# A change to a kernel

A Trainium2 kernel in raw Bass. Each change is traced through the code before it is run; then its result is given, and at the end why.

## The inputs

From the reference program:

~~~python
kernel_name = 'mk_perceiver_d2_seqx_r4_3e1d93'
~~~

The reference program's inputs, by name, type and shape:

~~~text
x: float32 [2, 64, 1024]
ctx_4096: float32 [2, 1024, 1024]
L0_xattn_x1_scale: float32 [1]
L0_xattn_x1_zp: float32 [1]
L0_xattn_x2_scale: float32 [1]
L0_xattn_x2_zp: float32 [1]
L0_attn_W_in: float32 [4096, 1024]
L0_attn_conv_w: float32 [2048, 4]
L0_attn_conv_b: float32 [2048]
L0_attn_Wx: float32 [96, 2048]
L0_attn_dt_ln_w: float32 [64]
L0_attn_b_ln_w: float32 [16]
L0_attn_c_ln_w: float32 [16]
L0_attn_Wdt: float32 [2048, 64]
L0_attn_dt_bias: float32 [2048]
L0_attn_A: float32 [2048, 16]
L0_attn_D_param: float32 [2048]
L0_attn_W_out: float32 [1024, 2048]
L0_ffn_W_base: float32 [1024, 1024]
L0_ffn_b_base: float32 [1024]
L0_ffn_W_router: float32 [8, 1024]
L0_ffn_A: float32 [8, 16, 1024]
L0_ffn_B: float32 [8, 1024, 16]
L1_xattn_Wq: float32 [1024, 1024]
L1_xattn_bq: float32 [1024]
L1_xattn_Wk: float32 [1024, 1024]
L1_xattn_bk: float32 [1024]
L1_attn_Wq: float32 [1024, 1024]
L1_attn_Wk: float32 [1024, 256]
L1_attn_Wv: float32 [1024, 256]
L1_attn_Wo: float32 [1024, 1024]
L1_ffn_up: float32 [16, 64, 256]
L1_ffn_down: float32 [16, 256, 64]
L1_ffn_perm: int32 [1024]
~~~

## The kernel

This version passes the check below. Parts that the changes do not touch are left out, as marked.

~~~python
from contextlib import ExitStack
import concourse.bass as bass
from concourse import mybir
ALU = mybir.AluOpType
ACT = mybir.ActivationFunctionType
AX = mybir.AxisListType.X
F32 = mybir.dt.float32
BF16 = mybir.dt.bfloat16
F32R = mybir.dt.float32r
I32 = mybir.dt.int32
U8 = mybir.dt.uint8
P = 128
B, L = 2, 64
D = 1024
KT = D // P
UK = 4
UN = 512
UNIT = UK * UN
SPARE = 2
SLOTS = 7
LN_EPS = 1e-5
DI = 2048
DT = DI // P
NS = 16
R = 64
CK = 4
NB = 2 * DI // UN
SSM = R + 2 * NS
RMS_EPS = 1e-6
GD = UN // P
NG = DT // GD
HN = NS // 2
STEPS = 2 * DT
SUMS = 6
DIRECT = 1
DVE_TIMES_C = (5, 11, 18, 24)
STATES = 4
Z_AT = (2, 6)
DU_AT = (4, 10, 16)
GATE_AT = (8, 13, 19, 30)
GATE_TILE_AT = (2, 4, 6, 8, 10, 12, 14, 16, 18, 20, 21, 22, 24, 25, 26, 27)
GATE_HALF = 2
NE, RANK = 8, 16
LORA_SCALE = 2.0
XSCALE = 1.0 / 32.0
H, HKV, DH = 32, 8, 32
GQ = H // HKV
ASCALE = float(DH) ** -0.5
MH, MD, MM = 16, 64, 256
QMID = 128.0
# ... lines 51 to 64 left out
def perceiver(nc, dram, out):
    units = unit_list()
    first = {}
# ... lines 68 to 71 left out
    with ExitStack() as stack:
        def sb(name, shape, dtype=F32):
            return stack.enter_context(nc.sbuf_tensor(name, shape, dtype))
        def sem(name):
            return stack.enter_context(nc.semaphore(name))
# ... lines 77 to 79 left out
        hT = sb("hT", [P, KT, P])
        ident = sb("ident", [P, P])
        small = sb("small", [P, 640])
        with nc.sbuf_tensor("arena_halves", [P, 24576], F32R) as arena_r:
            pass
        arena = sb("arena", [P, 24576])
        with nc.sbuf_tensor("rounded", [P, 4 * DI], F32R) as rounded:
            pass
        plain = sb("plain", [P, 4 * DI])
        split = sb("split", [P, 2, KT, P], F32R)
        psum = stack.enter_context(nc.psum_tensor("psum", [P, 8, 512], F32))
        def carve(tile, start, *dims):
            size = 1
            for d in dims:
                size *= d
            ap = tile[:, start:start + size]
            if len(dims) == 2:
                ap = ap.rearrange("p (a b) -> p a b", a=dims[0])
            if len(dims) == 3:
                ap = ap.rearrange("p (a b c) -> p a b c", a=dims[0], b=dims[1])
            return ap
# ... lines 101 to 145 left out
        codes_junk = carve(arena, 9216, D)
        ctx_code = arena[:, 13408:13408 + UNIT // 2].bitcast(U8).rearrange("p (s n) -> p s n", s=2)
        q1_code = arena[:, 14432:14432 + D // 4].bitcast(U8)
        uT = arena[:, 0:DT * B * (L + 3)].rearrange("p (k b t) -> p k b t", k=DT, b=B)
        zbuf = carve(arena, 0, NG, UN)
        uc = carve(arena, 2144, DT, P)
        delta = carve(arena, 4192, DT, P)
        sg = carve(arena, 6240, DT, P)
        cwide = carve(arena, 8288, NS * P)
        dA = carve(arena, 10336, 3, HN * P)
        state = [plain[:, 3 * HN * P:4 * HN * P]] + [carve(arena, 13408 + HN * P * i, HN * P) for i in range(STATES - 1)]
        cdiag = carve(arena, 23296, NS, L)
        ident2 = carve(arena, 24320, L)
        proj = carve(arena, 16480, 3, UN)
        tanh = carve(arena, 18016, 2, UN)
        wxT = carve(arena, 19040, DT, SSM)
        wdtT = carve(arena, 20576, DI)
        a_par = carve(arena, 22624, DT, NS)
        ssm = carve(arena, 22880, SSM)
        rms_junk = carve(arena, 22976, R)
        dtT = carve(arena, 23040, P)
        half_ones = carve(arena, 23168, P)
        bdiag = plain[:, 0:NS * L].rearrange("p (n t) -> p n t", n=NS)
        du = plain[:, NS * L:NS * L + DI]
        sg_high = carve(arena_r, 4192 - UN, DT, P)
        sg_low = carve(arena_r, 6240, DT, P)
        unit_halves = [ap.rearrange("p (a k n) -> p a k n", a=2, k=UK) for ap in (
            rounded[:, 2 * UNIT:4 * UNIT], rounded[:, 0:2 * UNIT], arena_r[:, 11392:11392 + 2 * UNIT])]
        w_ar = carve(arena, 0, KT, NE * RANK + NE)
        lora_b = carve(arena, 1088, D)
        bk = carve(arena, 19040, D)
        b_base = arena[0:1, 20576:20576 + D]
        ones_row = arena[0:1, 2112:2112 + P]
        bq = carve(arena, 21600, D)
        lora_g = carve(arena, 23296, NE, RANK)
        lora_gT = carve(arena, 23424, P)
        above = carve(arena, 23552, NE, NE)
        ties = carve(arena, 23616, NE, NE)
        ring_more = carve(arena, 7168, UNIT)
        ring_spare = carve(arena, 11392, SPARE, UNIT)
        xq = carve(arena, 0, D)
        xq_split = carve(arena_r, 4096, 2, KT * P).rearrange("p a (k t) -> p a k t", k=KT)
        xk = carve(arena, 2048, D)
        xkT = carve(arena, 3072, KT, P)
        prob = carve(arena, 4096, D)
        probT = carve(arena, 5120, KT, P)
        junk = carve(arena, 1024, D)
        rope_c = carve(arena, 0, D)
        rope_s = carve(arena, 1024, D)
        qrot = carve(arena, 2048, D)
        krot = carve(arena, 3072, HKV * DH)
        krep = carve(arena, 3328, HKV, GQ, DH)
        aqT = carve(arena, 4352, KT, P)
# ... lines 199 to 227 left out
        const_ready = sem("const_ready")
        stats_ready = sem("stats_ready")
        var_ready = sem("var_ready")
        rstd_ready = sem("rstd_ready")
        h_ready = sem("h_ready")
        hT_psum = sem("hT_psum")
        hT_lo = sem("hT_lo")
        hT_hi = sem("hT_hi")
        hs_high = sem("hs_high")
        hs_low = sem("hs_low")
        hT_sum = sem("hT_sum")
        x_ready = sem("x_ready")
        dve_step = sem("dve_step")
        act_step = sem("act_step")
        scales_ready = sem("scales_ready")
        ctx_scaled = sem("ctx_scaled")
        q1_ready = sem("q1_ready")
        qneg_ready = sem("qneg_ready")
        q_step = sem("q_step")
        q_summed = sem("q_summed")
        x_offset = sem("x_offset")
        q1_psum = sem("q1_psum")
        q1T_ready = sem("q1T_ready")
        q_done = sem("q_done")
        edge_zero = sem("edge_zero")
        conv_halved = sem("conv_halved")
        first_tap = sem("first_tap")
        proj_psum = sem("proj_psum")
        proj_sb = sem("proj_sb")
        projT_psum = sem("projT_psum")
        projT_read = sem("projT_read")
        conv_half = sem("conv_half")
        tanh_ready = sem("tanh_ready")
        gated = sem("gated")
        ssm_psum = sem("ssm_psum")
        ssm_sum = sem("ssm_sum")
        ssm_inv = sem("ssm_inv")
        ssm_normed = sem("ssm_normed")
        dtT_psum = sem("dtT_psum")
        dtT_ready = sem("dtT_ready")
        z_psum = sem("z_psum")
        z_abs = sem("z_abs")
        z_exp = sem("z_exp")
        softlog = sem("softlog")
        delta_ready = sem("delta_ready")
        du_ready = sem("du_ready")
        duT_psum = sem("duT_psum")
        du_copied = sem("du_copied")
        bdiag_ready = sem("bdiag_ready")
# ... lines 277 to 347 left out
        g_hi = sem("g_hi")
        up_psum = sem("up_psum")
        hidden_ready = sem("hidden_ready")
        down_psum = sem("down_psum")
        o_high = sem("o_high")
        o_low = sem("o_low")
        placed = sem("placed")
        y_ready = sem("y_ready")
        last_use = [(ctx_scaled, n + 1 + n // 7) for n in range(8)]
        middle = 0
        split_units = []
        split_done = []
        def uses(*signals, split=False):
            nonlocal middle
            for signal in signals:
                if signal is None:
                    middle += 1
                    signal = (unit_used, middle)
                if split:
                    split_units.append(len(last_use))
                    split_done.append(signal)
                    signal = (unit_low, len(split_done))
                last_use.append(signal)
        for j in range(NB):
            uses(None, (proj_psum, j + 1))
        uses(None, None)
        uses(None, None)
        for nh in range(2):
            uses(None, (y_psum, nh + 1), split=True)
        uses(None, None, None, None, split=True)
        uses(None, (xq_psum, 1), None, (xq_psum, 2), split=True)
        uses(None, None, (xk_psum, 1), (xk_psum, 2), split=True)
        for signal in (score_psum, xatt_psum):
            for pair in range(2):
                uses(None)
                last_use.append(last_use[-1])
            uses((signal, 1), (signal, 1), (signal, 2), (signal, 2))
        uses(None, (kv_psum, 1), split=True)
        uses(None, (aq_psum, 1), None, (aq_psum, 2), split=True)
        uses(None, None, (ao_psum, 1), (ao_psum, 2), split=True)
        more = first["x_wq"] + 1
        spare = range(first["ctx_again"], first["ctx_again"] + SPARE)
        before_spare = split_done[sum(n < spare[0] for n in split_units) - 1]
        turns = []
        slot_of = []
        for n in range(len(units)):
            if n in spare:
                slot_of.append(SLOTS + 1 + spare.index(n))
            else:
                turns.append(n % SLOTS if n < more else SLOTS if n == more else turns[-SLOTS - 1])
                slot_of.append(turns[-1])
        def place(n):
            if slot_of[n] > SLOTS:
                return ring_spare[:, slot_of[n] - SLOTS - 1, :]
            return ring_more if slot_of[n] == SLOTS else ring[:, slot_of[n], :]
        def before(n):
            return max(m for m in range(n) if slot_of[m] == slot_of[n])
        def slot(n):
            return place(n).rearrange("p (k n) -> p k n", k=UK)
        def arrived(eng, n):
            if n in spare:
                eng.wait_ge(unit_in[SLOTS + 1], 16 * SPARE)
            else:
                eng.wait_ge(unit_in[slot_of[n]], 16 * slot_of[:n + 1].count(slot_of[n]))
        def code_parts(n):
            return (slice(0, UNIT // 2), slice(UNIT // 2, UNIT)) if n == 7 else (slice(0, UNIT),)
        def proj_bank(j):
            return j % 3 if j <= NG else 4
        def turn_bank(j):
            return 3 + j % 2 if j < NG else 5
        def z_bank(g):
            return 6 + g if g < 2 else 5
        def input_bank(s, b):
            return 2 * (s % 2) + b
        def rows_of(b):
            return slice(L * b, L * b + L)
        def wide(ap, count):
            n = ap.shape[1]
            return ap.rearrange("p (u n) -> p u n", u=1).to_broadcast([P, count, n])
        def along(ap, count):
            n = ap.shape[1]
            return ap.rearrange("p (n u) -> p n u", u=1).to_broadcast([P, n, count])
# ... lines 430 to 456 left out
        def _(pool):
# ... lines 458 to 465 left out
            def rstd_of(n):
                pool.wait_ge(var_ready, n + 1)
                pool.tensor_tensor(rstd, var_eps, minus_half[:, 0:1], ALU.pow).then_inc(rstd_ready, 1)
# ... lines 469 to 475 left out
            def q(ins):
                q_steps[0] += 1
                ins.then_inc(q_step, 1)
                pool.wait_ge(q_step, q_steps[0])
# ... lines 480 to 494 left out
            def time_by_u(g):
                pool.wait_ge(delta_ready, g + 1)
                v = slice(GD * g, GD * g + GD)
                pool.tensor_tensor(zbuf[:, g, :].rearrange("p (k t) -> p k t", k=GD), delta[:, v, :], uc[:, v, :],
                                   ALU.mult).then_inc(du_ready, 1)
            def states(s):
                return state[s % STATES].rearrange("p (b q) -> p b q", b=B)
            products = 0
            for s in range(STEPS - DIRECT):
                if s in DVE_TIMES_C:
                    pool.wait_ge(dve_prod, DVE_TIMES_C.index(s) + 1)
                else:
                    pool.wait_ge(scan_done, s + 1)
                    if s < 2:
# ... lines 509 to 533 left out
            for r in range(GQ):
                pool.wait_ge(hmax_ready, r + 1)
                v = aprob[:, r, :, :]
                pool.tensor_tensor(v, v, along(hmax[:, r, :], L), ALU.subtract).then_inc(as_ready, 1)
            rstd_of(5)
        @block.scalar
        def _(act):
            steps = [0]
            def step(ins):
                steps[0] += 1
                ins.then_inc(act_step, 1)
                act.wait_ge(act_step, steps[0])
            act.dma_start(quant, dram["quant"].to_broadcast([P, 4])).then_inc(quant_in, 16)
            act.dma_start(tri, dram["tri"]).then_inc(tri_in, 16)
            act.wait_ge(const_ready, 3)
            step(act.activation(const_warm, const_warm, ACT.Identity))
            act.wait_ge(scales_ready, 1)
            for n in range(8):
                if n == 2:
                    act.wait_ge(q1_ready, 1)
                    act.activation(codes_junk, h[:, :], ACT.Copy, accum_out=q_sum).then_inc(q_summed, 1)
                arrived(act, n)
                if n >= 2:
                    act.wait_ge(ctx_coded, n - 1)
                for cols in code_parts(n):
                    act.activation(ctx_code[:, n % 2, cols], ring[:, slot_of[n], cols], ACT.Identity, bias=quant[:, 3:4],
                                   scale=qrec[:, 1:2]).then_inc(ctx_scaled, 1)
            def left_high(turned, count):
                for half in range(2):
                    act.wait_ge(turned, count + half - 1)
                    v = slice(4 * half, 4 * half + 4)
                    act.activation(split[:, 0, v, :], psum[:, 6 + half, :], ACT.Copy).then_inc(hs_high, 1)
            act.wait_ge(hT_psum, 1)
            act.activation(hT[:, 0:4, :], psum[:, 6, :], ACT.Copy).then_inc(hT_lo, 1)
            def proj_copy(j):
                act.wait_ge(proj_psum, j + 1)
                if j >= 3:
                    act.wait_ge(projT_psum, j - 2)
                act.activation(proj[:, j % 3, :], psum[:, proj_bank(j), :], ACT.Copy).then_inc(proj_sb, 1)
            def half_tanh(n):
                act.wait_ge(conv_half, n + 1)
                if n >= 2:
                    act.wait_ge(gated, n - 1)
                v = uc[:, GD * n:GD * n + GD, :].rearrange("p k t -> p (k t)")
                act.activation(tanh[:, n % 2, :], v, ACT.Tanh).then_inc(tanh_ready, 1)
            def gate_tanh(q):
                act.wait_ge(projT_psum, NG + q + 1)
                act.wait_ge(gated, NG + q - 1)
                act.activation(tanh[:, q % 2, :], psum[:, turn_bank(NG + q), :], ACT.Tanh, scale=0.5).then_inc(tanh_ready, 1)
            def softplus_exp(g):
                act.wait_ge(z_psum, g + 1)
                v = delta[:, GD * g:GD * g + GD, :]
                act.activation(v, psum[:, z_bank(g), :].rearrange("p (k t) -> p k t", k=GD), ACT.Abs).then_inc(z_abs, 1)
                act.wait_ge(z_abs, g + 1)
                act.activation(v, v, ACT.Exp, scale=-1.0).then_inc(z_exp, 1)
            def softplus_log(g):
                act.wait_ge(z_exp, g + 1)
                v = delta[:, GD * g:GD * g + GD, :]
                act.activation(v, v, ACT.Ln, bias=1.0).then_inc(softlog, 1)
            def du_copy(g):
                act.wait_ge(duT_psum, g + 1)
                act.activation(du[:, UN * g:UN * g + UN], psum[:, 5, :], ACT.Copy).then_inc(du_copied, 1)
            def c_copy(c):
                act.wait_ge(c_psum, 2)
                act.activation(cwide[:, UN * c:UN * c + UN], psum[:, c, :], ACT.Copy).then_inc(c_ready, 1)
            def last_tap(g):
                act.wait_ge(projT_read, g + 1)
                for k in range(GD * g, GD * g + GD):
                    last = act.activation(uc[:, k, :].rearrange("p (b t) -> p b t", b=B), uT[:, k, :, CK - 1:], ACT.Identity,
                                          bias=conv_b[:, k:k + 1], scale=conv_w[:, k, CK - 1:CK])
                last.then_inc(first_tap, 1)
            for j in range(3):
                proj_copy(j)
                last_tap(j)
                if j:
                    half_tanh(j - 1)
            proj_copy(3)
            half_tanh(2)
            half_tanh(3)
            proj_copy(4)
            act.wait_ge(dtT_psum, 1)
            act.wait_ge(const_ready, 5)
            act.activation(dtT[0:R, :], psum[0:R, 5, 128:256], ACT.Copy).then_inc(dtT_ready, 1)
            act.preload_act_table_set("natural_log_exp_and_others")
            def decay(s, between=None):
                k = s // 2
                act.wait_ge(delta_ready, k // GD + 1)
                if s == 0:
                    act.wait_ge(edge_zero, 1)
                if s >= 3:
                    act.wait_ge(scan_done, s - 2)
                for n in range(HN):
                    if n == HN // 2 and between:
                        between()
                    to = dA[:, s % 3, :].rearrange("p (b n t) -> p b n t", b=B, n=HN)[:, :, n, 1:]
                    of = delta[:, k, :].rearrange("p (b t) -> p b t", b=B)[:, :, 1:]
                    state_no = HN * (s % 2) + n
                    last = act.activation(to, of, ACT.Exp, scale=a_par[:, k, state_no:state_no + 1])
# ... lines 632 to 641 left out
            def gated_high(g):
                act.wait_ge(yg_ready, g + 1)
                v = slice(GD * g, GD * g + GD)
                act.activation(sg_high[:, v, :], sg[:, v, :], ACT.Copy).then_inc(sg_high_ready, 1)
            def high(m):
                arrived(act, split_units[m])
                if m >= 3:
                    act.wait_ge(*split_done[m - 3])
                if m % 3 == 2 and split_units[m - 3] < spare[0] < split_units[m]:
                    act.wait_ge(*last_use[spare[-1]])
                act.activation(unit_halves[m % 3][:, 0, :, :], slot(split_units[m]), ACT.Copy).then_inc(unit_high, 1)
            for s in range(3, STEPS):
                decay(s)
# ... lines 655 to 667 left out
                if s == 26:
                    act.wait_ge(du_copied, NG)
                    act.dma_start(lora_b, dram["lora_b"]).then_inc(rank_in, 16)
                    act.dma_start(w_ar, dram["w_ar"]).then_inc(rank_in, 16)
# ... lines 672 to 685 left out
            for half in range(2):
                act.wait_ge(hs_low, half + 1)
                act.activation(hT[:, 4 * half:4 * half + 4, :], psum[:, 6 + half, :], ACT.Copy).then_inc(hT_sum, 1)
            high(7)
            high(8)
            act.wait_ge(top_ready, 1)
            act.activation(gate, logit, ACT.Exp, bias=top).then_inc(exp_ready, 1)
            act.wait_ge(gT_psum, 1)
            act.activation(lora_gT, psum[:, 3, 0:P], ACT.Copy).then_inc(gT_ready, 1)
            high(9)
            high(10)
# ... lines 697 to 699 left out
            def query_high(half):
                act.wait_ge(xqT_psum, half + 1)
                act.activation(xq_split[:, 0, 4 * half:4 * half + 4, :], psum[:, 4 + half, :], ACT.Copy).then_inc(xs_high, 1)
            query_high(0)
            high(13)
# ... lines 705 to 707 left out
            act.wait_ge(xk_psum, 1)
            act.activation(xk[:, 0:UN], psum[:, 2, :], ACT.Copy).then_inc(xk_lo, 1)
            act.wait_ge(xkT_psum, 1)
            act.activation(xkT[:, 0:4, :], psum[:, 6, :], ACT.Copy).then_inc(xkT_lo, 1)
            act.wait_ge(sbias_ready, 1)
            for nh in range(2):
                act.activation(prob[:, nh * UN:nh * UN + UN], psum[:, nh, :], ACT.Exp, bias=sbias, scale=XSCALE,
                               accum_out=ssum2[:, nh:nh + 1]).then_inc(prob_ready, 1)
            act.wait_ge(probT_psum, 1)
            act.activation(probT[:, 0:4, :], psum[:, 4, :], ACT.Copy).then_inc(probT_lo, 1)
            high(16)
            left_high(hT_psum, 8)
# ... lines 720 to 727 left out
            for b in range(B):
                rows = slice(L * b, L * b + L)
                to = vdup[rows, b, :].rearrange("p (h d) -> p h d", h=HKV)
                act.activation(to[:, :, 0:DH], psum[rows, 0, 256:512].rearrange("p (h d) -> p h d", h=HKV),
                               ACT.Copy).then_inc(v_ready, 1)
            high(21)
            for n in range(2):
                act.wait_ge(akT_psum, n + 1)
                act.activation(akT[:, 4 * n:4 * n + 4, :], psum[:, 4 + n, :], ACT.Copy).then_inc(akT_ready, 1)
            for n in range(2):
                high(22 + n)
                act.wait_ge(aqT_psum, n + 1)
                act.activation(aqT[:, 4 * n:4 * n + 4, :], psum[:, 6 - 2 * n, :], ACT.Copy).then_inc(aqT_ready, 1)
            for r in range(GQ):
                act.wait_ge(as_ready, r + 1)
                act.activation(aprob[:, r, :, :], aprob[:, r, :, :], ACT.Exp).then_inc(ap_ready, 1)
                if r % 2:
                    act.wait_ge(apT_psum, r)
                    act.activation(aprobT[:, 4 * r - 4:4 * r, :], psum[:, 3 + r, :], ACT.Copy).then_inc(apT_even, 1)
            high(24)
            left_high(attnT_psum, 2)
            high(25)
            left_high(hT_psum, 10)
            act.wait_ge(g_psum, 1)
            act.activation(picked[:, 0:UN], psum[:, 4, :], ACT.Copy).then_inc(picked_lo, 1)
            act.wait_ge(gT_turned, 1)
            act.activation(gT[:, 0:4, :], psum[:, 6, :], ACT.Copy).then_inc(g_lo, 1)
            for q in range(4):
                for r in range(2):
# ... lines 757 to 760 left out
            act.wait_ge(down_psum, 1)
            act.activation(split[:, 0, 0:4, :], psum[:, 0, :], ACT.Copy).then_inc(o_high, 1)
        @block.tensor
        def _(pe):
            def transpose4(bank, tile, first_col, signal):
                for k in range(4):
                    c = first_col + P * k
                    last = pe.transpose(psum[:, bank, P * k:P * k + P], tile[:, c:c + P], ident[:, :])
                last.then_inc(signal, 1)
# ... lines 770 to 805 left out
            def left_half(a, k):
                return split[:, a, k, :]
            def transpose_h(n):
                for half in range(2):
                    pe.wait_ge(h_ready, 2 * n + half + 1)
                    transpose4(6 + half, h, UN * half, hT_psum)
            transpose_h(1)
            def turn(j):
                pe.wait_ge(proj_sb, j + 1)
                if j >= 2 and j < NG:
                    pe.wait_ge(projT_read, j - 1)
                if j == NG:
                    pe.wait_ge(delta_ready, 4)
                if j > NG:
                    pe.wait_ge(du_copied, min(j - NG + 2, NG))
                if j == NB - 1:
                    pe.wait_ge(gated, NB - 1)
                transpose4(turn_bank(j), proj[:, j % 3, :], 0, projT_psum)
            w_in = first["w_in"]
            def w_in_product(j, k):
                u = 2 * j + k // UK
                if k == 0 and j >= 3:
                    pe.wait_ge(*((proj_sb, j - 2) if j <= NG else (proj_sb, j) if j > NG + 1 else (projT_read, NG)))
                if k % UK == 0:
                    pe.wait_ge(hT_lo, 1)
                    pe.wait_ge(hT_hi, 1)
                    arrived(pe, w_in + u)
                last = pe.matmul(psum[:, proj_bank(j), :], hT[:, k, :], slot(w_in + u)[:, k % UK, :], start=(k == 0),
                                 stop=(k == KT - 1))
                if k % UK == UK - 1:
                    last.then_inc(proj_psum if k == KT - 1 else unit_used, 1)
            gate_tiles = iter([(j, k) for j in range(NG, NB) for k in range(KT)])
            def gate_products(count):
                for _ in range(count):
                    w_in_product(*next(gate_tiles))
            def small_projection(g):
                if g == 0:
                    pe.wait_ge(mamba_in, 80)
                pe.wait_ge(gated, g + 1)
                for k in range(GD * g, GD * g + GD):
                    last = pe.matmul(psum[:, 5, 0:SSM], uc[:, k, :], wxT[:, k, :], start=(k == 0), stop=(k == DT - 1))
                if g == NG - 1:
                    last.then_inc(ssm_psum, 1)
            def time_steps(g):
                if g == 0:
                    pe.wait_ge(const_ready, 5)
                    pe.wait_ge(dtT_ready, 1)
                if g >= 2:
                    pe.wait_ge(du_copied, g - 1)
                for k in range(GD * g, GD * g + GD):
                    last = pe.matmul(psum[:, z_bank(g), P * (k % GD):P * (k % GD) + P], wdtT[0:R + 1, P * k:P * k + P],
                                     dtT[0:R + 1, :], start=True, stop=True)
                last.then_inc(z_psum, 1)
            def turn_dt():
                pe.wait_ge(ssm_normed, 1)
                pe.transpose(psum[0:R, 5, 128:256], ssm[:, 0:R], ident[:, :]).then_inc(dtT_psum, 1)
            def spread_c(half):
                if half == 0:
                    pe.wait_ge(cdiag_ready, 1)
                    pe.wait_ge(proj_sb, NG + 1)
                for b in range(B):
                    last = pe.matmul(psum[:, 2 * half + b, :], half_ones[rows_of(b), :],
                                     cdiag[rows_of(b), HN * half:HN * half + HN, :], start=True, stop=True)
                last.then_inc(c_psum, 1)
            def turn_du(g):
                pe.wait_ge(du_ready, g + 1)
                if g == 0:
                    pe.wait_ge(ssm_sum, 1)
                if g == 1:
                    pe.wait_ge(delta_ready, 3)
                if g >= 2:
                    pe.wait_ge(gated, NG + g - 1)
                transpose4(5, zbuf[:, g, :], 0, duT_psum)
            def scan_input(s):
                if s % (2 * GD) == 0:
                    pe.wait_ge(du_copied, s // (2 * GD) + 1)
                if s == 0:
                    pe.wait_ge(bdiag_ready, 1)
                    pe.wait_ge(c_rest, 2)
                if s == 1:
                    pe.wait_ge(c_rest, 3)
                    pe.wait_ge(c_ready, 1)
                if s >= 2:
                    pe.wait_ge(scan_done, s - 1)
                k = s // 2
                left = slice(P * k, P * k + P)
                right = slice(HN * (s % 2), HN * (s % 2) + HN)
                for b in range(B):
                    last = pe.matmul(psum[:, input_bank(s, b), :], du[rows_of(b), left], bdiag[rows_of(b), right, :], start=True,
                                     stop=True)
                last.then_inc(dbu_ready, 1)
            for j in range(NG):
                for k in range(KT):
                    if j and k == 2:
                        turn(j - 1)
                    w_in_product(j, k)
            gate_products(1)
            turn(3)
            gate_products(5)
            for g in range(3):
                small_projection(g)
            gate_products(1)
            small_projection(3)
            gate_products(3)
            turn_dt()
            gate_products(1)
            time_steps(0)
            time_steps(1)
            gate_products(2)
            spread_c(0)
            spread_c(1)
            turn_du(0)
            gate_products(2)
            scan_input(0)
            gate_products(1)
            scan_input(1)
            def state_sum(s):
                paired = s < STEPS - DIRECT
                pe.wait_ge(*((pairs_ready, s + 1) if paired else (dve_prod, len(DVE_TIMES_C) + s - STEPS + DIRECT + 1)))
                k = s // 2
                g = k // GD
                if s % (2 * GD) == 0 and g < 2:
                    pe.wait_ge(delta_ready, g + 1)
                if g >= 2:
                    pe.wait_ge(yg_ready, g - 1)
                cols = slice(P * (k % GD), P * (k % GD) + P)
                v = state[s % STATES].rearrange("p (b n t) -> p n b t", b=B, n=HN)
                count = SUMS if paired else HN
                for n in range(count):
                    last = pe.matmul(psum[:, 6 + g % 2, cols], ident[:, :], v[:, n, :, :],
                                     start=(s % 2 == 0 and n == 0), stop=(s % 2 == 1 and n == count - 1))
                last.then_inc(reduced, 1)
            for s in range(2, STEPS):
# ... lines 939 to 943 left out
                if s in GATE_AT:
                    turn(NG + GATE_AT.index(s))
                if s in GATE_TILE_AT:
                    gate_products(1)
                if s >= 3:
                    state_sum(s - 3)
            def output(nh, k):
                u = first["w_out"] + nh + 2 * (k // GD)
                if k % GD == 0:
                    arrived(pe, u)
                if k == 0:
                    pe.wait_ge(gated, NB)
                last = pe.matmul(psum[:, 4 + nh, :], sg[:, k, :], slot(u)[:, k % GD, :], start=(k == 0), stop=False)
                if k % GD == GD - 1:
                    last.then_inc(unit_used, 1)
# ... lines 959 to 970 left out
            for nh in range(2):
                for g in range(GATE_HALF, NG):
                    pe.wait_ge(sg_low_ready, g - GATE_HALF + 1)
                    split_products(4 + nh, lambda a, k: (sg_low if a else sg_high)[:, k, :], 2 * nh + g - GATE_HALF, GD * g,
                                   False, g == NG - 1, y_psum if g == NG - 1 else unit_used)
            pe.wait_ge(bias_in, 48)
            pe.wait_ge(ones_set, 1)
# ... lines 978 to 987 left out
            def experts(nh):
                pe.matmul(psum[:, nh, :], lora_gT, lora_b[:, UN * nh:UN * nh + UN], start=False, stop=True).then_inc(base_psum, 1)
            def first_experts():
                pe.wait_ge(g_ready, 1)
                pe.transpose(psum[:, 3, 0:P], lora_g.rearrange("p e r -> p (e r)"), ident[:, :]).then_inc(gT_psum, 1)
                pe.wait_ge(gT_ready, 1)
                experts(0)
# ... lines 995 to 998 left out
            def query_half(a, k):
                return xq_split[:, a, k, :]
# ... lines 1001 to 1016 left out
            def batched(bank, left, u0, kh, signal):
                arrived(pe, u0)
                arrived(pe, u0 + 1)
                for k in range(UK):
                    for b in range(B):
                        last = pe.matmul(psum[L * b:L * b + L, bank, :], left[:, UK * kh + k, L * b:L * b + L],
                                         slot(u0 + b)[:, k, :], start=(kh == 0 and k == 0), stop=(kh == 1 and k == UK - 1))
                last.then_inc(signal if kh else unit_used, 1)
            pe.wait_ge(xkT_lo, 1)
            for kh in range(2):
# ... lines 1027 to 1053 left out
            def scores(r, half):
                for j in range(4 * half, 4 * half + 4):
                    for b in range(B):
                        rows = slice(DH * r, DH * r + DH)
                        cols = slice(L * b, L * b + L)
                        last = pe.matmul(psum[cols, r, L * j:L * j + L], aqT[rows, j, cols], akT[rows, j, cols],
                                         start=True, stop=True, tile_position=(DH * r, L * b))
                if half:
                    last.then_inc(as_psum, 1)
# ... lines 1063 to 1071 left out
            def turn_prob(r):
                pe.wait_ge(ap_ready, r + 1)
                transpose4(4 + r, flat[:, r, :], 0, apT_psum)
            def weighted_values(r):
                pe.wait_ge(*((apT_odd if r % 2 else apT_even), r // 2 + 1))
                if r % 2 == 0:
                    pe.wait_ge(hmax_ready, 3 + r // 2)
# ... lines 1079 to 1100 left out
            def second_half():
                pe.wait_ge(attn_ready, 2)
                transpose4(7, attn, UN, attnT_psum)
# ... lines 1104 to 1118 left out
            for half in range(2):
                pe.wait_ge(picked_hi if half else picked_lo, 1)
                transpose4(6 + half, picked, UN * half, gT_turned)
            up = place(first["mlp_up"]).rearrange("p (a m) -> p a m", a=MH // 2)
# ... lines 1123 to 1125 left out
            for a in range(MH // 2):
                pe.wait_ge(g_hi if a >= 4 else g_lo, 1)
                for m in range(2):
                    for r in range(2):
# ... lines 1130 to 1143 left out
            for nh in range(2):
                for part, signal in enumerate((o_high, o_low)):
                    for k in range(KT):
                        if nh == 0 and k % 4 == 0:
                            pe.wait_ge(signal, k // 4 + 1)
                        if nh == 0 and part == 0:
                            pe.wait_ge(place_ready, k + 1)
                        last = pe.matmul(psum[:, 2 + nh, :], split[:, part, k, :], onehot[:, k, UN * nh:UN * nh + UN],
                                         start=(part == 0 and k == 0), stop=(part == 1 and k == KT - 1))
                last.then_inc(placed, 1)
        @block.vector
        def _(dve):
            steps = [0]
            def step(ins):
                steps[0] += 1
                ins.then_inc(dve_step, 1)
                dve.wait_ge(dve_step, steps[0])
            def halves(nh):
                return slice(UN * nh, UN * nh + UN)
            def statistics(nh):
                dve.bn_stats(stats[:, nh, :], x[:, halves(nh)]).then_inc(stats_ready, 1)
            def norm(n):
                dve.wait_ge(stats_ready, 2 * n + 2)
                step(dve.bn_aggr(mv, stats.rearrange("p a b -> p (a b)")))
                dve.tensor_scalar(var_eps, mv[:, 1:2], LN_EPS, None, ALU.add).then_inc(var_ready, 1)
                dve.wait_ge(rstd_ready, n + 1)
                for nh in range(2):
                    dve.tensor_scalar(h[:, halves(nh)], x[:, halves(nh)], mv[:, 0:1], rstd, ALU.subtract,
                                      ALU.mult).then_inc(h_ready, 1)
            updates = [0]
            def x_updated(ins):
                ins.then_inc(x_ready, 1)
                updates[0] += 1
                dve.wait_ge(x_ready, updates[0])
                statistics((updates[0] - 1) % 2)
            def add_to_x(nh, bank):
                x_updated(dve.tensor_tensor(x[:, halves(nh)], x[:, halves(nh)], psum[:, bank, :], ALU.add))
# ... lines 1181 to 1187 left out
            step(dve.tensor_scalar(q1_code, h[:, :], qrec[:, 0:1], quant[:, 2:3], ALU.mult, ALU.add))
            dve.tensor_scalar(h[:, :], q1_code, QMID, None, ALU.subtract).then_inc(q1_ready, 1)
            dve.tensor_scalar(qneg, quant[:, 2:4], -1.0, QMID, ALU.mult, ALU.add).then_inc(qneg_ready, 1)
            def code(n):
                for part, cols in enumerate(code_parts(n)):
                    dve.wait_ge(ctx_scaled, n + part + 1)
                    dve.tensor_scalar(q2[:, n, cols], ctx_code[:, n % 2, cols], QMID, None, ALU.subtract).then_inc(ctx_coded, 1)
            code(0)
            for half in range(2):
# ... lines 1197 to 1199 left out
            def context_offset(nh):
                dve.wait_ge(q_done, nh + 1)
                step(dve.scalar_tensor_tensor(out=x[:, halves(nh)], in0=psum[:, 2 + nh, :], scalar=q_col, in1=x[:, halves(nh)],
                                              op0=ALU.mult, op1=ALU.add))
            def context_product(nh):
                x_updated(dve.scalar_tensor_tensor(out=x[:, halves(nh)], in0=psum[:, nh, :], scalar=q_s12,
                                                   in1=x[:, halves(nh)], op0=ALU.mult, op1=ALU.add))
            code(2)
            code(3)
            code(4)
            code(5)
            code(6)
            code(7)
            dve.wait_ge(x_offset, 1)
            for nh in range(2):
                context_offset(nh)
                context_product(nh)
            norm(1)
            def left_low(count):
                for half in range(2):
                    v = slice(4 * half, 4 * half + 4)
                    dve.wait_ge(hs_high, count + half - 1)
                    dve.tensor_tensor(split[:, 1, v, :], psum[:, 6 + half, :].rearrange("p (k t) -> p k t", k=4),
                                      split[:, 0, v, :].bitcast(F32), ALU.subtract).then_inc(hs_low, 1)
            dve.wait_ge(hT_psum, 2)
            dve.tensor_copy(hT[:, 4:8, :], psum[:, 7, :]).then_inc(hT_hi, 1)
            dve.wait_ge(mamba_in, 80)
            dve.wait_ge(edge_zero, 2)
            def conv_in(g):
                dve.wait_ge(projT_psum, g + 1)
                dve.tensor_copy(uT[:, GD * g:GD * g + GD, :, CK - 1:],
                                psum[:, turn_bank(g), :].rearrange("p (k b t) -> p k b t", k=GD, b=B)).then_inc(projT_read, 1)
            def conv(g):
                dve.wait_ge(projT_read, g + 1)
                if g < NG - 1:
                    dve.wait_ge(first_tap, g + 1)
                else:
                    for k in range(GD * g, GD * g + GD):
                        last = dve.tensor_scalar(uc[:, k, :].rearrange("p (b t) -> p b t", b=B), uT[:, k, :, CK - 1:],
                                                 conv_w[:, k, CK - 1:CK], conv_b[:, k:k + 1], ALU.mult, ALU.add)
                    step(last)
                for j in range(CK - 1):
                    for k in range(GD * g, GD * g + GD):
                        to = uc[:, k, :].rearrange("p (b t) -> p b t", b=B)
                        last = dve.scalar_tensor_tensor(out=to, in0=uT[:, k, :, j:j + L], scalar=conv_w[:, k, j:j + 1], in1=to,
                                                        op0=ALU.mult, op1=ALU.add)
                    if j < CK - 2:
                        step(last)
                last.then_inc(conv_half, 1)
            def silu(n):
                dve.wait_ge(tanh_ready, n + 1)
                if n < NG:
                    to = uc[:, GD * n:GD * n + GD, :].rearrange("p k t -> p (k t)")
                    of = to
                else:
                    to = sg[:, GD * (n - NG):GD * (n - NG) + GD, :].rearrange("p k t -> p (k t)")
                    of = psum[:, turn_bank(n), :]
                dve.scalar_tensor_tensor(out=to, in0=tanh[:, n % 2, :], scalar=1.0, in1=of, op0=ALU.add,
                                         op1=ALU.mult).then_inc(gated, 1)
            dve.tensor_scalar(small[:, 320:416], small[:, 320:416], 0.5, None, ALU.mult).then_inc(conv_halved, 1)
            dve.wait_ge(conv_halved, 1)
            conv_in(0)
            conv(0)
            conv_in(1)
            silu(0)
            conv(1)
            conv_in(2)
            silu(1)
            conv(2)
            conv_in(3)
            silu(2)
            conv(3)
            silu(3)
            dve.wait_ge(ssm_psum, 1)
            step(dve.tensor_copy(ssm, psum[:, 5, 0:SSM]))
            parts = [(0, R), (R, R + NS), (R + NS, SSM)]
            for i, (a, c) in enumerate(parts):
                step(dve.tensor_tensor_reduce(out=rms_junk[:, 0:c - a], in0=ssm[:, a:c], in1=ssm[:, a:c], scale=1.0, scalar=0.0,
                                              op0=ALU.mult, op1=ALU.add, accum_out=rms_sum[:, i:i + 1]))
            for i, (a, c) in enumerate(parts):
                last = dve.tensor_scalar(rms_var[:, i:i + 1], rms_sum[:, i:i + 1], 1.0 / (c - a), RMS_EPS, ALU.mult, ALU.add)
            last.then_inc(ssm_sum, 1)
            dve.wait_ge(ssm_inv, 1)
            for i, (a, c) in enumerate(parts):
                dve.scalar_tensor_tensor(out=ssm[:, a:c], in0=ssm[:, a:c], scalar=rms_inv[:, i:i + 1], in1=rms_w[:, a:c],
                                         op0=ALU.mult, op1=ALU.mult).then_inc(ssm_normed, 1)
            dve.wait_ge(ssm_normed, 3)
            dve.wait_ge(const_ready, 6)
            dve.tensor_tensor(bdiag, wide(ident2, NS), along(ssm[:, R:R + NS], L), ALU.mult).then_inc(bdiag_ready, 1)
            def softplus_out(g):
                dve.wait_ge(softlog, g + 1)
                v = delta[:, GD * g:GD * g + GD, :].rearrange("p k t -> p (k t)")
                dve.scalar_tensor_tensor(out=v, in0=psum[:, z_bank(g), :], scalar=0.0, in1=v, op0=ALU.max,
                                         op1=ALU.add).then_inc(delta_ready, 1)
            def c_rest_copy(c):
                dve.wait_ge(c_psum, c // 2 + 1)
                dve.tensor_copy(cwide[:, UN * c:UN * c + UN], psum[:, c, :]).then_inc(c_rest, 1)
# ... lines 1297 to 1303 left out
            def scan(s):
                dve.wait_ge(dA_ready, s + 1)
                dve.wait_ge(dbu_ready, s + 1)
                if s >= STATES:
                    dve.wait_ge(reduced, s - STATES + 1)
                p = input_bank(s, 0)
                dve.tensor_tensor_scan(state[s % STATES], dA[:, s % 3, :], psum[:, p:p + 2, :].rearrange("p a b -> p (a b)"),
                                       0.0, ALU.mult, ALU.add).then_inc(scan_done, 1)
            def times_c(s):
                dve.wait_ge(scan_done, s + 1)
                c = cwide[:, HN * P * (s % 2):HN * P * (s % 2) + HN * P]
                dve.tensor_tensor(state[s % STATES], state[s % STATES], c, ALU.mult).then_inc(dve_prod, 1)
            def gate_y(g):
                dve.wait_ge(reduced, 2 * GD * (g + 1))
                for k in range(GD * g, GD * g + GD):
                    cols = slice(P * (k % GD), P * (k % GD) + P)
                    last = dve.scalar_tensor_tensor(out=uc[:, k, :], in0=uc[:, k, :], scalar=d_par[:, k:k + 1],
                                                    in1=psum[:, 6 + g % 2, cols], op0=ALU.mult, op1=ALU.add)
                step(last)
                v = slice(GD * g, GD * g + GD)
                dve.tensor_tensor(sg[:, v, :], sg[:, v, :], uc[:, v, :], ALU.mult).then_inc(yg_ready, 1)
            def gated_low(g):
                dve.wait_ge(sg_high_ready, g - GATE_HALF + 1)
                v = slice(GD * g, GD * g + GD)
                dve.tensor_tensor(sg_low[:, v, :], sg[:, v, :], sg_high[:, v, :].bitcast(F32), ALU.subtract).then_inc(
                    sg_low_ready, 1)
            for s in range(STEPS):
# ... lines 1331 to 1337 left out
                if s in GATE_AT:
                    silu(NG + GATE_AT.index(s))
                if s >= 12 and (s - 12) % 8 == 0:
                    gate_y((s - 12) // 8)
            def low(m):
                dve.wait_ge(unit_high, m + 1)
                unit = unit_halves[m % 3]
                dve.tensor_tensor(unit[:, 1, :, :], slot(split_units[m]), unit[:, 0, :, :].bitcast(F32),
                                  ALU.subtract).then_inc(unit_low, 1)
            gated_low(GATE_HALF)
            low(0)
# ... lines 1349 to 1390 left out
            def query(nh):
                dve.wait_ge(xq_psum, nh + 1)
                dve.tensor_tensor(xq[:, halves(nh)], psum[:, nh, :], bq[:, halves(nh)], ALU.add).then_inc(xq_ready, 1)
            def query_low(half):
                dve.wait_ge(xs_high, half + 1)
                v = slice(4 * half, 4 * half + 4)
                dve.tensor_tensor(xq_split[:, 1, v, :], psum[:, 4 + half, :].rearrange("p (k t) -> p k t", k=4),
                                  xq_split[:, 0, v, :].bitcast(F32), ALU.subtract).then_inc(xs_low, 1)
            query(0)
            low(12)
# ... lines 1401 to 1438 left out
            def rotate(source, heads, to, signal):
                v = source.rearrange("p (h d) -> p h d", h=heads)
                c = rope_c[:, 0:heads * DH].rearrange("p (h d) -> p h d", h=heads)
                s = rope_s[:, 0:heads * DH].rearrange("p (h d) -> p h d", h=heads)
                hd = DH // 2
                dve.tensor_tensor(c, v, wide(cosf, heads), ALU.mult)
                dve.tensor_tensor(s[:, :, 0:hd], v[:, :, hd:], wide(sinf[:, 0:hd], heads), ALU.mult)
                step(dve.tensor_tensor(s[:, :, hd:], v[:, :, 0:hd], wide(sinf[:, hd:], heads), ALU.mult))
                dve.tensor_tensor(to.rearrange("p (h d) -> p h d", h=heads), c, s, ALU.add).then_inc(signal, 1)
# ... lines 1448 to 1469 left out
            def prob_copy(r):
                dve.wait_ge(apT_psum, r + 1)
                dve.tensor_copy(aprobT[:, 4 * r:4 * r + 4, :], psum[:, 4 + r, :]).then_inc(apT_odd, 1)
            def divide(hi):
                dve.wait_ge(pv_psum, hi + 1)
                for odd in range(2):
                    q = 2 * odd + hi
                    o = psum[:, q, 0:HKV * (DH + 1)].rearrange("p (n d) -> p n d", n=HKV)
                    inv = oinv[:, q, :]
                    step(dve.reciprocal(inv.rearrange("p (n u) -> p n u", u=1), o[:, :, DH:]))
                    for a in range(2):
                        to = attn.rearrange("p (r j d) -> p r j d", r=GQ, j=HKV)[:, 2 * hi + a, odd::2, :]
                        last = dve.tensor_tensor(to, o[:, 4 * a:4 * a + 4, 0:DH], along(inv[:, 4 * a:4 * a + 4], DH), ALU.mult)
                last.then_inc(attn_ready, 1)
            def attn_low(half):
                v = slice(4 * half, 4 * half + 4)
                dve.wait_ge(hs_high, 7 + half)
                dve.tensor_tensor(split[:, 1, v, :], psum[:, 6 + half, :].rearrange("p (k t) -> p k t", k=4),
                                  split[:, 0, v, :].bitcast(F32), ALU.subtract).then_inc(hs_low, 1)
            prob_copy(1)
            divide(0)
# ... lines 1491 to 1508 left out
            def split_half(half, bank, high, low):
                v = slice(4 * half, 4 * half + 4)
                if half:
                    dve.tensor_copy(split[:, 0, v, :], psum[:, bank, :]).then_inc(high, 1)
                dve.wait_ge(high, half + 1)
                dve.tensor_tensor(split[:, 1, v, :], psum[:, bank, :].rearrange("p (k t) -> p k t", k=4),
                                  split[:, 0, v, :].bitcast(F32), ALU.subtract).then_inc(low, 1)
            dve.wait_ge(o_high, 1)
            split_half(0, 0, o_high, o_low)
# ... lines 1518 to 1522 left out
def kernel(**inputs):
# ... lines 1524 to 1527 left out
    def blocks(w):
        k, n = w.shape
        w = w.reshape(k // (UK * P), UK, P, n // UN, UN).transpose(3, 0, 2, 1, 4)
        return w.reshape(-1, P, UNIT)
    def tiles(w):
        return w.reshape(w.shape[0] // P, P, -1).transpose(1, 0, 2)
    def both(w0, w1):
        return np.stack([blocks(w0), blocks(w1)], 1).reshape(-1, P, UNIT)
    ctx = f["ctx_4096"]
    half = DH // 2
# ... lines 1538 to 1581 left out
    dram = {name: nc.dram_tensor(f"in_{name}", a.shape, mybir.dt.from_np(a.dtype), kind="ExternalInput").ap()
            for name, a in arrays.items()}
    out = nc.dram_tensor("out", (P, D), F32, kind="ExternalOutput").ap()
# ... lines 1585 to 1588 left out
~~~

## The check

Each version is built for the chip and then run in the instruction-level simulator with its race detector on. The run must end, and the outputs must be finite and agree with the reference within bounds. A version can fail by a data race, a semaphore race, a deadlock, NaN or inf, wrong values, a read of memory that it has not written, or a refusal by the build. The simulator fills memory that was never written with NaN and refuses most reads of bytes that still belong to an earlier tile.

## Change 1, to the kernel above

~~~diff
--- before.py
+++ after.py
@@ -171,6 +171,8 @@
         sg_low = carve(arena_r, 6240, DT, P)
         unit_halves = [ap.rearrange("p (a k n) -> p a k n", a=2, k=UK) for ap in (
             rounded[:, 2 * UNIT:4 * UNIT], rounded[:, 0:2 * UNIT], arena_r[:, 11392:11392 + 2 * UNIT])]
+        u_halves = [rounded[:, 2 * UNIT * n:2 * UNIT * n + 2 * UNIT].rearrange("p (a k n) -> p a k n", a=2, k=UK)
+                    for n in range(2)]
         w_ar = carve(arena, 0, KT, NE * RANK + NE)
         lora_b = carve(arena, 1088, D)
         bk = carve(arena, 19040, D)
@@ -249,6 +251,10 @@
         q1_psum = sem("q1_psum")
         q1T_ready = sem("q1T_ready")
         q_done = sem("q_done")
+        u_left_high = sem("u_left_high")
+        u_left_low = sem("u_left_low")
+        u_unit_high = sem("u_unit_high")
+        u_unit_low = sem("u_unit_low")
         edge_zero = sem("edge_zero")
         conv_halved = sem("conv_halved")
         first_tap = sem("first_tap")
@@ -369,7 +375,7 @@
                     signal = (unit_low, len(split_done))
                 last_use.append(signal)
         for j in range(NB):
-            uses(None, (proj_psum, j + 1))
+            uses(None, (u_unit_low, j + 1) if j < NG else (proj_psum, j + 1))
         uses(None, None)
         uses(None, None)
         for nh in range(2):
@@ -565,6 +571,16 @@
                     act.activation(split[:, 0, v, :], psum[:, 6 + half, :], ACT.Copy).then_inc(hs_high, 1)
             act.wait_ge(hT_psum, 1)
             act.activation(hT[:, 0:4, :], psum[:, 6, :], ACT.Copy).then_inc(hT_lo, 1)
+            act.wait_ge(hT_hi, 1)
+            act.activation(split[:, 0, 4:8, :], hT[:, 4:8, :], ACT.Copy).then_inc(u_left_high, 1)
+            def u_high(j):
+                n = first["w_in"] + 2 * j + 1
+                arrived(act, n)
+                if j >= 2:
+                    act.wait_ge(proj_psum, j - 1)
+                act.activation(u_halves[j % 2][:, 0, :, :], slot(n), ACT.Copy).then_inc(u_unit_high, 1)
+            u_high(0)
+            u_high(1)
             def proj_copy(j):
                 act.wait_ge(proj_psum, j + 1)
                 if j >= 3:
@@ -604,6 +620,8 @@
                 last.then_inc(first_tap, 1)
             for j in range(3):
                 proj_copy(j)
+                if j < 2:
+                    u_high(2 + j)
                 last_tap(j)
                 if j:
                     half_tanh(j - 1)
@@ -894,11 +912,23 @@
                     last = pe.matmul(psum[:, input_bank(s, b), :], du[rows_of(b), left], bdiag[rows_of(b), right, :], start=True,
                                      stop=True)
                 last.then_inc(dbu_ready, 1)
+            def u_split_products(j):
+                pe.wait_ge(u_left_low, 1)
+                pe.wait_ge(u_unit_low, j + 1)
+                unit = u_halves[j % 2]
+                for k in range(UK):
+                    for w in range(2):
+                        pe.matmul(psum[:, proj_bank(j), :], split[:, 0, UK + k, :], unit[:, w, k, :], start=False, stop=False)
+                for k in range(UK):
+                    last = pe.matmul(psum[:, proj_bank(j), :], split[:, 1, UK + k, :], unit[:, 0, k, :], start=False,
+                                     stop=(k == UK - 1))
+                last.then_inc(proj_psum, 1)
             for j in range(NG):
-                for k in range(KT):
+                for k in range(UK):
                     if j and k == 2:
                         turn(j - 1)
                     w_in_product(j, k)
+                u_split_products(j)
             gate_products(1)
             turn(3)
             gate_products(5)
@@ -1223,6 +1253,16 @@
                                       split[:, 0, v, :].bitcast(F32), ALU.subtract).then_inc(hs_low, 1)
             dve.wait_ge(hT_psum, 2)
             dve.tensor_copy(hT[:, 4:8, :], psum[:, 7, :]).then_inc(hT_hi, 1)
+            dve.wait_ge(u_left_high, 1)
+            dve.tensor_tensor(split[:, 1, 4:8, :], hT[:, 4:8, :], split[:, 0, 4:8, :].bitcast(F32),
+                              ALU.subtract).then_inc(u_left_low, 1)
+            def u_low(j):
+                dve.wait_ge(u_unit_high, j + 1)
+                unit = u_halves[j % 2]
+                dve.tensor_tensor(unit[:, 1, :, :], slot(first["w_in"] + 2 * j + 1), unit[:, 0, :, :].bitcast(F32),
+                                  ALU.subtract).then_inc(u_unit_low, 1)
+            u_low(0)
+            u_low(1)
             dve.wait_ge(mamba_in, 80)
             dve.wait_ge(edge_zero, 2)
             def conv_in(g):
@@ -1259,9 +1299,11 @@
             dve.tensor_scalar(small[:, 320:416], small[:, 320:416], 0.5, None, ALU.mult).then_inc(conv_halved, 1)
             dve.wait_ge(conv_halved, 1)
             conv_in(0)
+            u_low(2)
             conv(0)
             conv_in(1)
             silu(0)
+            u_low(3)
             conv(1)
             conv_in(2)
             silu(1)
~~~

### Trace

1. The diff by hunk.
 - New views `u_halves[0]` = `rounded[:, 0:4096]` and `u_halves[1]` = `rounded[:, 4096:8192]`, each shaped [P, 2, 4, 512] in F32R. They share bytes with `plain`.
 - Four new semaphores: `u_left_high`, `u_left_low`, `u_unit_high`, `u_unit_low`.
 - `last_use` of unit `w_in+2j+1`, j<4, becomes `(u_unit_low, j+1)`.
 - ACT: `split[:, 0, 4:8, :]` from `hT`; `u_high(0)`, `u_high(1)` before the loop; `u_high(2+j)` after `proj_copy(j)` for j=0,1.
 - PE: for j<4, k runs over 0..3 in F32, then `u_split_products(j)` adds 12 F32R products into `proj_bank(j)`.
 - DVE: `split[:, 1, 4:8, :]`; `u_low(0)`, `u_low(1)`; `u_low(2)` after `conv_in(0)`; `u_low(3)` after `silu(0)`.

2. Shapes and arithmetic. UNIT = 2048, so `2 * UNIT * n` gives 0 and 4096, and the second view ends at 8192 = 4*DI, exactly the width of `rounded`. `split[:, 0, UK + k, :]` takes hT tiles 4..7. The second unit's `slot(n)[:, k]` holds the same rows, which `w_in_product` reached as `slot(w_in + u)[:, k % UK, :]` with k=4..7. High×high, high×low and low×high are summed, and low×low is dropped. The k tiles agree.

3. Operand legality. ACT writes F32R into SBUF from `hT` and the ring. DVE subtracts an F32 bitcast from an F32 tensor and writes F32R. All SBUF operands start at partition 0, and PE writes 512 fp32 columns, which is one bank. Both matmul operands are F32R. Nothing illegal appears.

4. Is the accumulation group intact? For j=0, k=0 has `start=True`. Then k=1..3 and the 12 split products follow with `start=False`, and `stop` is set only at the last. The Trainium skill's PSUM page says a first matmul clears `has_written` over the one bank and the quadrants it writes. `turn(j - 1)` falls inside the open group at k=2, but goes to bank 3 or 4, while `proj_bank` is 0, 1, 2, 0. The open group's bits survive.

5. Are the PE signals still counted correctly? For j<4, k=3 gives `last.then_inc(unit_used)`, once per j as before. The removed k=7 branch incremented `proj_psum`; `last.then_inc(proj_psum, 1)` in `u_split_products` replaces it, so its values stay 1..4. Gate blocks j=4..7 still run k=0..7. `(proj_psum, j + 1)` for them stays true.

6. Removed wait: PE no longer calls `arrived` for units 2j+1. PE no longer reads those ring slots; ACT calls `arrived(act, n)`, and DVE reads after `u_unit_high`. Assuming the usual sizes, with 8 context units first, `w_in` is 8, so the units are 9, 11, 13, 15 in slots 2, 4, 6, 1. Could slot 2 be refilled with unit 16 while ACT or DVE reads it? Its release is `(u_unit_low, 1)`, incremented by DVE on completion of its read, which followed `dve.wait_ge(u_unit_high, j + 1)` and so ACT's read. Both readers are covered, and the count in `unit_in[2]` cannot move past ACT's wait value before that. The loader's own lines are left out.

7. Reuse of `u_halves[0]` at j=2. `u_high(2)` waits `proj_psum` ≥ 1, reached when PE's last product of j=0 completes. Since PE starts those products only after `u_unit_low` ≥ 1, DVE's read of half 0 is also finished. `u_low(2)` waits `u_unit_high` ≥ 3, which follows that same release. For j=3, `u_high(3)` waits `proj_psum` ≥ 2, with the same chain for half 1. No access is left unordered.

8. Left operand. `hT_hi` is raised by DVE's copy; ACT waits it, writes `split` high, raises `u_left_high`; DVE waits, writes the low half, raises `u_left_low`; PE waits that once before its first read. Both parts are written under those names before any read.

9. Earlier tenants of `plain` or `split`. Lines 101–145 are left out, so `q2` or others may live there. ACT starts after `hT_psum` and `hT_hi`, which follow `norm(1)`, which follows both `context_product` calls and their `q_done` waits. PE completes matmuls in program order per the skill's TensorE page, so its context reads precede `transpose_h(1)`. A hidden writer at that moment cannot be judged.

10. Later tenants. `bdiag` = `plain[:, 0:1024]` is written by DVE after `ssm_psum`, incremented by `small_projection(3)`, issued after all `u_split_products`. `du` (1024:3072) waits `duT_psum`, later still, and `state[0]` (3072:4096) waits `dbu_ready`. `high(0)` writes 4096:8192 after `proj_psum` 4 was passed in `proj_copy(3)`. `left_high` on `split` comes later still on ACT. All are ordered.

11. Deadlock, start. ACT: the high part needs `hT_hi` from DVE, `u_high(0)` and `u_high(1)` need only arrivals, and slots 2 and 4 are released by `ctx_scaled`. DVE: low part, `u_low(0)`, `u_low(1)`. PE: j=0 finishes, `proj_psum`=1. ACT `proj_copy(0)`, `u_high(2)` (unit 13, slot 6, freed by context unit 6), then `last_tap(0)` waiting `projT_read` 1. PE finishes `turn(0)` inside j=1 on `proj_sb` 1; DVE does `conv_in(0)`, then `u_low(2)` on `u_unit_high` 3, already coming, then `conv(0)` on `first_tap` 1. No circle.

12. Deadlock, middle. PE ends j=1 with `u_unit_low` 2, giving `proj_psum` 2. ACT `proj_copy(1)`, then `u_high(3)`: unit 15 reuses slot 1 after unit 8, whose release is `unit_used` 1, raised in j=0. PE reaches `turn(1)` in j=2 on `proj_sb` 2; DVE `conv_in(1)` sets `projT_read` 2; ACT `last_tap(1)`, `half_tanh(0)` on `conv_half` 1. DVE `silu(0)`, then `u_low(3)` on `u_unit_high` 4, already issued before `last_tap(1)`.

13. Deadlock, last trip. PE j=2 needs `u_unit_low` 3, given before `conv(0)`. ACT `proj_copy(2)` sets `proj_sb` 3. PE j=3 waits `proj_sb` 1, `turn(2)` waits `proj_sb` 3 and `projT_read` 1, then `u_unit_low` 4 is given after `silu(0)`. ACT `proj_copy(3)` waits `projT_psum` 1. The chain ends.

14. Single engine per semaphore: `u_left_high` and `u_unit_high` come only from ACT, `u_left_low` and `u_unit_low` only from DVE. Each wait value can be met only one way. Four more semaphores are added, though the full total cannot be formed here.

15. Accuracy. The dropped low×low term and rounding of the low halves are the size of those in the existing `sg_high`/`sg_low` output path; only half of the contraction changes. The bound is not printed, leaving a little risk.

16. Weighing: no fault found. The riskiest new access is ACT's rewrite of `u_halves[0]` in `u_high(2)`, closed by `act.wait_ge(proj_psum, j - 1)`. Residual risk lies in unseen uses of `plain` and the numeric bound. The forecast is that the version passes.

Verdict before the run: it passes the check (chance of passing: 87 in 100).

### Result

The version passed the check. It also gave the right result on a Trainium2 chip.

## Why change 1 passed

A near version failed with a data race:

~~~text
PsumBankConflict: PSUM bank conflict (core 0): Activation READ(psum) and the earlier DVE READ(psum) both use PSUM bank 7, partitions 0-31, and nothing orders them: the earlier instruction is DVE instruction #32 and engine Activation is only synchronized with DVE instructions through #31.
Prior Instruction I-2723 : DVE TensorCopy wait:S[hT_psum]>=2 out=[dt.float32@hT_set+512:[[1024, 128], [1, 512]]] in=[dt.float32@psum_set+3584:[[4096, 128], [1, 512]]]  update:S[hT_hi]++1
[cut]
~~~

From that version to this one:

~~~diff
--- before.py
+++ after.py
@@ -572,7 +572,6 @@
             act.wait_ge(hT_psum, 1)
             act.activation(hT[:, 0:4, :], psum[:, 6, :], ACT.Copy).then_inc(hT_lo, 1)
-            for half in range(2):
-                act.wait_ge(hT_psum, 1 + half)
-                act.activation(split[:, 0, 4 * half:4 * half + 4, :], psum[:, 6 + half, :], ACT.Copy).then_inc(u_left_high, 1)
+            act.wait_ge(hT_hi, 1)
+            act.activation(split[:, 0, 4:8, :], hT[:, 4:8, :], ACT.Copy).then_inc(u_left_high, 1)
             def u_high(j):
                 n = first["w_in"] + 2 * j + 1
@@ -915,5 +914,5 @@
                 last.then_inc(dbu_ready, 1)
             def u_split_products(j):
-                pe.wait_ge(u_left_low, 2)
+                pe.wait_ge(u_left_low, 1)
                 pe.wait_ge(u_unit_low, j + 1)
                 unit = u_halves[j % 2]
@@ -1255,9 +1254,7 @@
             dve.wait_ge(hT_psum, 2)
             dve.tensor_copy(hT[:, 4:8, :], psum[:, 7, :]).then_inc(hT_hi, 1)
-            dve.wait_ge(u_left_high, 2)
-            for half in range(2):
-                v = slice(4 * half, 4 * half + 4)
-                dve.tensor_tensor(split[:, 1, v, :], psum[:, 6 + half, :].rearrange("p (k t) -> p k t", k=4),
-                                  split[:, 0, v, :].bitcast(F32), ALU.subtract).then_inc(u_left_low, 1)
+            dve.wait_ge(u_left_high, 1)
+            dve.tensor_tensor(split[:, 1, 4:8, :], hT[:, 4:8, :], split[:, 0, 4:8, :].bitcast(F32),
+                              ALU.subtract).then_inc(u_left_low, 1)
             def u_low(j):
                 dve.wait_ge(u_unit_high, j + 1)
~~~

The place where this could most easily have broken is PSUM bank 7, just before the u projection. DVE reads it in `dve.tensor_copy(hT[:, 4:8, :], psum[:, 7, :]).then_inc(hT_hi, 1)`, and ACT needs the same values for the high half of `split`. This version has ACT wait with `act.wait_ge(hT_hi, 1)` and then read `hT[:, 4:8, :]` from SBUF, so it does not touch bank 7 there.

The near version looped over both halves on ACT. It read `psum[:, 6 + half, :]` after only `act.wait_ge(hT_psum, 1 + half)`. At `half` = 1, ACT and DVE both waited for `hT_psum` to reach 2 and then both read bank 7. The message gives the DVE side: its input starts at `psum_set+3584`, which is 7 × 512, and it updates `hT_hi`. The ACT instruction is cut off; it is likely the `half` = 1 copy.

The deciding rule is in the message and on the Trainium skill's PSUM page: two engines may not use one bank and quadrant unordered, reads against reads included.

The `u_halves` reuse holds through `act.wait_ge(proj_psum, j - 1)`, because PE's products follow DVE's `u_unit_low`.

The trace in hindsight. The forecast was right. Steps 6, 7 and 11 to 13 carried it: slot release, half reuse and the wait chain all recount correctly.

One detail is false: step 10 says that `high(0)` writes 4096:8192, but it writes only the first half of that view, 4096:6144, and DVE's `low(0)` writes 6144:8192 after `unit_high`, so the order still holds. The trace is also incomplete. Step 8 names the `hT_hi` wait only for who writes `split`, and no step tests whether ACT and DVE share bank 7, although that was the nearest fault. Step 16 instead names the `u_halves[0]` rewrite as riskiest.

Step 6 takes `w_in` as 8 and rests on the left-out loader. Step 9 cannot see earlier tenants of `plain`, and step 15 lacks the bound. The pass and the correct chip result settle these doubts for the inputs that were run.

To carry over. When a change makes a second engine take values from a PSUM bank that another engine also evacuates, check that a semaphore orders the two reads, or that the second engine reads the SBUF copy after the first engine's completion signal.
